# A change to a kernel

A Trainium2 kernel in raw Bass. Each change is traced through the code before it is run; then its result is given, and at the end why.

## The inputs

From the reference program:

~~~python
kernel_name = 'mk_conv_preact_d4_conv_nhwc256_r4_08f536'
~~~

The reference program's inputs, by name, type and shape:

~~~text
x: float32 [8, 16, 16, 64]
L0_conv_weight: float32 [144, 16, 16]
L0_conv_bias: float32 [16, 16]
L0_conv_gamma: float32 [16]
L0_conv_beta: float32 [16]
L0_conv_alpha: float32 [1]
L1_conv_Wq: float32 [64, 64]
L1_conv_Wk: float32 [64, 64]
L1_conv_Wv: float32 [64, 64]
L1_conv_w_lr: float32 [64]
L1_conv_w_forget: float32 [64]
L1_conv_w_eta: float32 [64]
L1_conv_w1_0: float32 [64, 128]
L1_conv_w2_0: float32 [128, 64]
L1_conv_w1_1: float32 [64, 128]
L1_conv_w2_1: float32 [128, 64]
L2_conv_W_qkv: float32 [192, 64]
L3_conv_in_w: float32 [64, 192]
L3_conv_in_b: float32 [192]
L3_conv_out_w: float32 [64, 64]
L3_conv_out_b: float32 [64]
L3_conv_gamma: float32 [64]
L3_conv_beta: float32 [64]
~~~

## The kernel

This version passes the check below. Parts that the changes do not touch are left out, as marked.

~~~python
from contextlib import ExitStack
import numpy as np
import concourse.bass as bass
from concourse import mybir
F32 = mybir.dt.float32
BF16 = mybir.dt.bfloat16
ALU = mybir.AluOpType
ACT = mybir.ActivationFunctionType
AX_X = mybir.AxisListType.X
B, H, W, C = 8, 16, 16, 64
BH, J = 2, 4
HW = H * W
POS = J * HW
NT = 2 * POS
P = 128
E1 = 128
NS = H
TOK = B * W
NK = 9
PADW = H + 6
NHD = 8
BANK = 512
GEPS = 1e-5
GC = 0.044715
GS = float(np.sqrt(2.0 / np.pi))
EXP_PARTS = ((0, 4), (4, NK))
NORM_BANK = (7, 7, 5)
UP_BANKS = ((0, 1, 3, 7), (0, 1, 2, 3))
POOL_SET = {"zero": 1, "inv512": 2, "xpad": 3, "bd": 5, "kv": 7, "scan": 11}
MOMENTUM = ((0, BANK // 2), (0, 0), (2, BANK // 2), (2, 0))
GRAD_SCALE = 2.0 / (W * C)
MAX_LR = 0.1
CONST_COLS = {}
def _const_layout():
    at = 0
    for name, width in (("ident", P), ("pair_half", P), ("sum16", P), ("ones64", P), ("dup64", P),
                        ("center", C), ("center_t", P), ("half_sel", 2 * P), ("tok_sel", J * P), ("gate_scale", 2),
                        ("eps", 1), ("head_sum", 2 * 32)):
        CONST_COLS[name] = (at, at + width)
        at += width
    return at
NCONST = _const_layout()
PARAM_COLS = {}
def _param_layout():
    at = 0
    for name, width in (("conv_bias", 2), ("conv_gamma", 2), ("conv_beta", 2), ("conv_alpha", 1), ("wk", P), ("wv", P),
                        ("wq", P), ("gates", 6), ("mats_e", 3 * C), ("w1_0", E1), ("attn_q", P),
                        ("attn_k", P), ("attn_v", P), ("scan_w", 3 * P), ("scan_b", 3), ("out_w", P), ("out_b", 1),
                        ("ln_gamma", 1), ("ln_beta", 1)):
        PARAM_COLS[name] = (at, at + width)
        at += width
    return at
NPARAM = _param_layout()
def conv_attn_scan_kernel(nc, xs_d, band_d, const_d, param_d, out_d):
    ctx = ExitStack()
    with ctx:
        def sb(name, shape):
            return ctx.enter_context(nc.sbuf_tensor(name, shape, F32))
        sems = {}
        def sem(name):
            if name not in sems:
                sems[name] = ctx.enter_context(nc.semaphore(name))
            return sems[name]
        ps = ctx.enter_context(nc.psum_tensor("ps", [P, 8, BANK], F32))
# ... lines 65 to 67 left out
        def cst(name, rows=P):
            a, b = CONST_COLS[name]
            return const[0:rows, a:b]
        def par(name):
            a, b = PARAM_COLS[name]
            return param[:, a:b]
        ident = cst("ident")
        def carve(arena):
            at = [0]
            def take(*dims):
                n = int(np.prod(dims))
                flat = arena[:, at[0]:at[0] + n]
                at[0] += n
                if len(dims) == 1:
                    return flat
                names = "abc"[:len(dims)]
                return flat.rearrange(f"p ({' '.join(names)}) -> p {' '.join(names)}", **dict(zip(names, dims)))
            return take
# ... lines 86 to 121 left out
        keep_e = sb("keep_e", [P, NS * 8])
# ... lines 123 to 125 left out
        we = mem_cols(3, 8 * C)
        w10 = mem_cols(J * E1)
        wd = mem_cols(3, J * E1)
        qe = mem_cols(3, 8 * C)
        q10 = mem_cols(J * E1)
# ... lines 131 to 136 left out
        zero_bf = zero[:, 0:BANK // 2].bitcast(BF16)
# ... lines 138 to 170 left out
        def momentum(m, pairs=slice(0, 2)):
            bank, col = MOMENTUM[m]
            return ps[:, bank + pairs.start:bank + pairs.stop, col:col + BANK // 2]
        def two_banks(buf):
            return buf.rearrange("p (b n) -> p b n", b=2)
        th1 = ps[:, 4, P:2 * P]
        def acc_half(i):
            return slice(i * POS // 2, (i + 1) * POS // 2)
        ROW = W * (H + 1)
# ... lines 180 to 201 left out
        NWC = 4
        def seq_w(buf, lo, hi):
            return buf[:, :].rearrange("p (b w s) -> p b s w", w=W, s=H + 1)[:, lo:hi, 1:H + 1, :]
        def seq_b(buf, n):
            return buf[:, :].rearrange("p (w h s) -> p s h w", w=W, h=H)[:, 1 + 2 * n:3 + 2 * n]
        def seqs_b(buf, wc):
            n = W // NWC * H * (B + 1)
            return buf[:, wc * n:(wc + 1) * n]
        def bhw(ap, n=B):
            return ap.rearrange("p (b h w) -> p b h w", b=n, h=H)
        def shifted(buf, n):
            dy, dx = 3 * (n // 3), 3 * (n % 3)
            return buf[:, :, dy:dy + H, dx:dx + W]
        block = ctx.enter_context(nc.Block())
        @block.sync
        def _(sp):
            sp.dma_start(xs[:, :, :], xs_d).then_inc(sem("x_in"), 16)
            sp.dma_start(const[:, :], const_d).then_inc(sem("const_in"), 16)
            sp.dma_start(band[:, :], band_d).then_inc(sem("band_in"), 16)
            sp.dma_start(param[:, :], param_d).then_inc(sem("param_in"), 16)
            for q, half_ready in enumerate(("xo_ready", "xo_last")):
                sp.wait_ge(sem(half_ready), 1)
                sp.dma_start(out_d[:, q, :, :], xo[:, q, :, :]).then_inc(sem("out_done"), 16)
            sp.wait_ge(sem("out_done"), 32)
        @block.gpsimd
        def _(pool):
            pool.memset(zero[:, :], 0.0).then_inc(sem("pool_set"), 1)
            pool.memset(inv512[:, :], 1.0 / 512.0).then_inc(sem("pool_set"), 1)
            pool.memset(xpad[:, :, :, :], 0.0).then_inc(sem("pool_set"), 1)
            pool.memset(k_all[:, :], 0.0).then_inc(sem("pool_set"), 1)
            pool.memset(v_neg[:, :], 0.0).then_inc(sem("pool_set"), 1)
            pool.memset(kpad[:, :, :, :], 0.0).then_inc(sem("pool_set"), 1)
            pool.memset(vpad[:, :, :, :], 0.0).then_inc(sem("pool_set"), 1)
            pool.wait_ge(sem("const_in"), 16)
            pool.sem_inc(sem("pool_past"), 1)
            with pool.Fori(0, NS) as t:
                def kept_part(m, new):
                    pool.wait_ge(sem(new), t + 1)
                    pool.sem_inc(sem("pool_past"), 1)
                    pool.tensor_tensor(qe[:, m, :].rearrange("p (b d) -> p b d", b=8),
                                       we[:, m, :].rearrange("p (b d) -> p b d", b=8),
                                       keep_e[:, bass.ts(t, 8)].unsqueeze(2).broadcast_to([P, 8, C]),
                                       ALU.mult).then_inc(sem("kept_" + new), 1)
                def slope_factor(i, squared, ready, done):
                    pool.wait_ge(sem(squared), t + 1)
                    pool.sem_inc(sem("pool_past"), 1)
                    pool.tensor_scalar(z_e[:, i, :], z_sq[:, i, :], 6.0 * GC * GS, 2.0 * GS, ALU.mult, ALU.add).then_inc(sem("pool_link"), 1)
                    pool.wait_ge(sem(ready), t + 1)
                    pool.wait_ge(sem("pool_link"), 5 * t + 3 * i + 1)
                    pool.tensor_tensor(z_f[:, i, :], z_e[:, i, :], act_u[:, i, :], ALU.mult).then_inc(sem("pool_link"), 1)
                    pool.wait_ge(sem("pool_link"), 5 * t + 3 * i + 2)
                    pool.sem_inc(sem("pool_past"), 1)
                    pool.tensor_scalar(z_g[:, i, :], z_f[:, i, :], -1.0, None, ALU.add).then_inc(sem(done), 1)
                kept_part(1, "w11_new")
                pool.wait_ge(sem("w10_new"), 2 * t + 2)
                pool.sem_inc(sem("pool_past"), 1)
                pool.tensor_tensor(q10[:, :].rearrange("p (j e) -> p j e", j=J), w10[:, :].rearrange("p (j e) -> p j e", j=J),
                                   keep_d[:, bass.ts(t, J)].unsqueeze(2).broadcast_to([P, J, E1]),
                                   ALU.mult).then_inc(sem("kept_w10_new"), 1)
                slope_factor(0, "z0_sq", "u0_ready", "factor0")
                pool.wait_ge(sem("tanh0"), t + 1)
# ... lines 263 to 271 left out
            def separators(buf, length):
                pool.memset(buf[:, :].rearrange("p (n s) -> p n s", s=length + 1)[:, :, 0], 0.0).then_inc(sem("pool_set"), 1)
# ... lines 274 to 286 left out
            def scan_input(n):
                pool.wait_ge(sem("silu"), n + 1)
                pool.wait_ge(sem("lam_ready"), 2 * n + 2)
                pool.tensor_tensor(seq_w(inp, 2 * n, 2 * n + 2), bhw(rest)[:, 2 * n:2 * n + 2], bhw(silu)[:, 2 * n:2 * n + 2],
                                   ALU.mult).then_inc(sem("inp_ready"), 1)
            def both_along_h(n):
                cols = slice(2 * n * ROW, 2 * (n + 1) * ROW)
                pool.wait_ge(sem("scan_w"), n + 1)
                pool.tensor_tensor(sw[:, cols], sw[:, cols], rw[:, cols], ALU.add).then_inc(sem("pool_sum"), 1)
# ... lines 296 to 307 left out
        def _(act):
            act.preload_act_table_set("sqrt_and_others")
            act.wait_ge(sem("x_in"), 16)
            act.activation(sq[:, :, :], xs[:, :, :], ACT.Square).then_inc(sem("sq0"), 1)
            act.wait_ge(sem("const_in"), 16)
            act.wait_ge(sem("gvar0"), 1)
            act.activation(gst[:, 3, :], gst[:, 2, :], ACT.Sqrt, bias=cst("eps")).then_inc(sem("gstd0"), 1)
# ... lines 315 to 332 left out
            act.wait_ge(sem("kq_done"), 1)
            act.activation(sq[:, :, :], ps[:, 2:4, :], ACT.Square).then_inc(sem("kq_sq"), 1)
            act.preload_act_table_set("sqrt_and_others")
            act.activation(kraw[:, :], psf[:, 2 * BANK:4 * BANK], ACT.Copy).then_inc(sem("kraw"), 1)
            act.wait_ge(sem("kq_sum"), 1)
            act.activation(k_inv[:, :], ps[:, 0, 0:2 * J * BH], ACT.Sqrt).then_inc(sem("kq_norm"), 1)
            act.wait_ge(sem("kq_done"), 2)
            act.activation(sq[:, :, :], ps[:, 4:6, :], ACT.Square).then_inc(sem("kq_sq"), 1)
            act.wait_ge(sem("pool_set"), POOL_SET["bd"])
            act.wait_ge(sem("v_done"), 1)
            for b2 in range(BH):
                act.activation(v_neg[:, :].rearrange("p (t j g w) -> p g t j w", t=NS, j=J, g=BH)[64 * b2:64 * b2 + 64, b2],
                               psf[64 * b2:64 * b2 + 64, 6 * BANK:8 * BANK].rearrange("p (j t w) -> p t j w", j=J, t=NS),
                               ACT.Copy, scale=-1.0).then_inc(sem("v_ready"), 1)
            act.activation(qraw[:, :], psf[:, 4 * BANK:6 * BANK], ACT.Copy).then_inc(sem("qraw"), 1)
            act.wait_ge(sem("kq_sum"), 2)
            act.activation(q_inv[:, :], ps[:, 0, 2 * J * BH:4 * J * BH], ACT.Sqrt).then_inc(sem("kq_norm"), 1)
            act.preload_act_table_set("gelu_apprx_tanh_and_others")
            act.wait_ge(sem("kbd_ready"), 1)
            act.activation(k_now[:, :], k_all[:, 0:P], ACT.Copy).then_inc(sem("k_now"), 1)
            with act.Fori(0, NS) as t:
                def hidden(i, done, ready, squared):
                    act.wait_ge(sem(done), t + 1)
                    act.activation(act_u[:, i, :], ps[:, 4, P * i:P * i + P], ACT.Gelu_apprx_tanh).then_inc(sem(ready), 1)
                    act.activation(z_sq[:, i, :], ps[:, 4, P * i:P * i + P], ACT.Square).then_inc(sem(squared), 1)
                def tanh(i, out, y, th):
                    act.wait_ge(sem(y), t + 1)
                    act.activation(out, z_y[:, i, :], ACT.Tanh, scale=GS * GC).then_inc(sem(th), 1)
                def turned(m, tp, cp, scale=1.0):
                    act.wait_ge(sem(tp), t + 1)
                    act.activation(wd[:, m, :], ps[:, 6, :], ACT.Copy, scale=scale).then_inc(sem(cp), 1)
                def evicted(out, bank, col, done, ready):
                    act.wait_ge(sem(done), t + 1)
                    act.activation(out, ps[:, bank, col:col + P], ACT.Copy).then_inc(sem(ready), 1)
# ... lines 367 to 403 left out
            def spread_heads(n, slot):
                if n >= 2:
                    act.wait_ge(sem("att_tp"), n - 1)
                act.activation(attx[n % 2][:, :].rearrange("p (h d) -> p h d", d=C // NHD),
                               psf[:, 6 * BANK + slot * P:6 * BANK + (slot + 1) * P].unsqueeze(2).broadcast_to([P, P, C // NHD]),
                               ACT.Copy).then_inc(sem("attx_ready"), 1)
# ... lines 410 to 438 left out
            def root(q):
                act.wait_ge(sem("yvar"), 2 * q + 2)
                act.activation(yv[:, q * B:(q + 1) * B], yv[:, q * B:(q + 1) * B], ACT.Sqrt, scale=1.0 / C, bias=cst("eps"))\
                   .then_inc(sem("ystd"), 1)
# ... lines 443 to 450 left out
        def _(dve):
            linked = [0]
            def link(ins):
                linked[0] += 1
                ins.then_inc(sem("dve_link"), 1)
                dve.wait_ge(sem("dve_link"), linked[0])
# ... lines 457 to 461 left out
            def group_cols(row):
                return gst[:, row, :].rearrange("p (b g) -> p b g", b=B).unsqueeze(3).broadcast_to([P, B, C // 2, 2])
            def inner(q):
                return xpad[:, q, :, 1:C + 1].rearrange("p b (g k) -> p b g k", k=2)
            dve.wait_ge(sem("pool_set"), POOL_SET["xpad"])
            def less_mean(q):
                return dve.tensor_tensor(inner(q), xs[:, q, :].rearrange("p (b g k) -> p b g k", b=B, k=2), group_cols(0), ALU.subtract)
# ... lines 469 to 502 left out
            def group_norm(n):
                for j in (2, 3, 0, 1) if n == 2 else range(J):
                    if n == 2 and j == 0:
                        dve.wait_ge(sem("x3_ready"), 1)
                    src = xc
                    if n == 0:
                        if j == 0:
                            dve.wait_ge(sem("x1_tp"), 1)
                        if j == 2:
                            dve.wait_ge(sem("x1_ready"), 1)
                        src = psf[:, 2 * BANK:4 * BANK]
                    dve.bn_stats(nst[:, j, :], src[:, j * HW:(j + 1) * HW]).then_inc(sem("bn_part"), 1)
                if n == 0:
                    dve.wait_ge(sem("x1_ready"), 2)
                dve.wait_ge(sem("bn_part"), J * (n + 1))
                for j in range(J):
                    last = dve.bn_aggr(nmv[:, j, :], nst[:, j, :])
                link(last)
                link(dve.tensor_tensor(nsm[:, 4, :], nmv[:, :, 0], nmv[:, :, 0], ALU.mult))
                dve.tensor_copy(nsm[:, 6, :], nmv[:, :, 0])
                dve.tensor_tensor(nsm[:, 7, :], nsm[:, 4, :], nmv[:, :, 1], ALU.add).then_inc(sem("npart"), 1)
                dve.wait_ge(sem("ngroup"), n + 1)
                link(dve.tensor_copy(nsm[:, 0:2, :], ps[:, NORM_BANK[n], 0:2 * J].rearrange("p (s j) -> p s j", s=2)))
                link(dve.tensor_tensor(nsm[:, 3, :], nsm[:, 0, :], nsm[:, 0, :], ALU.mult))
                dve.tensor_tensor(nsm[:, 1, :], nsm[:, 1, :], nsm[:, 3, :], ALU.subtract).then_inc(sem("nvar"), 1)
                dve.wait_ge(sem("nstd"), n + 1)
                link(dve.reciprocal(nsm[:, 5, :], nsm[:, 2, :]))
                for j in range(J):
                    dve.tensor_scalar(xn[:, j * HW:(j + 1) * HW], xc[:, j * HW:(j + 1) * HW], nsm[:, 0, j:j + 1],
                                      nsm[:, 5, j:j + 1], ALU.subtract, ALU.mult).then_inc(sem("xn_ready"), 1)
            group_norm(0)
            for m, new in ((1, "w11_new"), (0, "w20_new"), (2, "w21_new")):
                dve.tensor_copy(qe[:, m, :].rearrange("p (b d) -> p b d", b=8),
                                par("mats_e")[:, m * C:(m + 1) * C].unsqueeze(1).broadcast_to([P, 8, C])).then_inc(sem("kept_" + new), 1)
            dve.tensor_copy(q10[:, :].rearrange("p (j e) -> p j e", j=J), par("w1_0").unsqueeze(1).broadcast_to([P, J, E1]))\
               .then_inc(sem("kept_w10_new"), 1)
            dve.wait_ge(sem("gate_sig"), 1)
            link(dve.tensor_reduce(gsum[:, :], gates[:, :].rearrange("p (n w) -> p n w", w=W), AX_X, ALU.add))
            dve.tensor_scalar(vals[:, :], gsum[:, :], cst("gate_scale", 6)[:, 0:1], cst("gate_scale", 6)[:, 1:2], ALU.mult, ALU.add)\
               .then_inc(sem("vals"), 1)
            dve.wait_ge(sem("kq_norm"), 1)
            link(dve.tensor_scalar(k_inv[:, :], k_inv[:, :], 1e-12, None, ALU.max))
            link(dve.reciprocal(k_inv[:, :], k_inv[:, :]))
            dve.tensor_copy(nrm[:, :].rearrange("p (n c) -> p n c", c=C),
                            k_inv[:, :].unsqueeze(2).broadcast_to([P, 2 * J * BH, C])).then_inc(sem("k_spread"), 1)
            dve.wait_ge(sem("pool_set"), POOL_SET["bd"])
            dve.wait_ge(sem("kraw"), 1)
            dve.wait_ge(sem("inv_tp"), 1)
            for b2 in range(BH):
                s = slice(64 * b2, 64 * b2 + 64)
                last = dve.tensor_tensor(kbd[:, :].rearrange("p (t j g w) -> p g t j w", t=NS, j=J, g=BH)[s, b2],
                                         kraw[s, :].rearrange("p (j t w) -> p t j w", j=J, t=NS),
                                         psf[s, 2 * BANK:4 * BANK].rearrange("p (j t w) -> p t j w", j=J, t=NS), ALU.mult)
            last.then_inc(sem("kbd_ready"), 1)
            dve.wait_ge(sem("coef_ps"), 1)
            for i, buf in ((0, eta_e), (1, keep_e)):
                dve.tensor_copy(buf[:, :].rearrange("p (t j g) -> p g j t", t=NS, j=J),
                                ps[:, 1, 128 * i:128 * i + 128].rearrange("p (g j t) -> p g j t", g=BH, j=J))
            for i, buf in ((0, eta_d), (1, keep_d)):
                dve.tensor_copy(buf[:, :].rearrange("p (t j) -> p j t", t=NS),
                                ps[:, 1, 256 + 64 * i:320 + 64 * i].rearrange("p (j t) -> p j t", j=J))
            dve.tensor_copy(lrn[:, :], ps[:, 1, 384:384 + NS]).then_inc(sem("coef_ready"), 1)
            dve.wait_ge(sem("kq_norm"), 2)
            link(dve.tensor_scalar(q_inv[:, :], q_inv[:, :], 1e-12, None, ALU.max))
            link(dve.reciprocal(q_inv[:, :], q_inv[:, :]))
            dve.tensor_copy(hf[:, :].rearrange("p (n c) -> p n c", c=C),
                            q_inv[:, :].unsqueeze(2).broadcast_to([P, 2 * J * BH, C])).then_inc(sem("q_spread"), 1)
            dve.wait_ge(sem("coef_ready"), 1)
            for grad in ("g10", "g21", "g11", "g20"):
                dve.wait_ge(sem(grad), 1)
            def updated(m, new, grad, count):
                dve.wait_ge(sem(grad), count)
                dve.wait_ge(sem("kept_" + new), count)
                dve.tensor_tensor(two_banks(we[:, m, :]), momentum(m), two_banks(qe[:, m, :]), ALU.add).then_inc(sem(new), 1)
            def updated_w10(half, count):
                dve.wait_ge(sem("g10"), count)
                dve.wait_ge(sem("kept_w10_new"), count)
                cols = slice(half * BANK // 2, (half + 1) * BANK // 2)
                dve.tensor_tensor(w10[:, cols], momentum(3, slice(half, half + 1)), q10[:, cols], ALU.add).then_inc(sem("w10_new"), 1)
            with dve.Fori(0, NS) as t:
                def mom_scale(m):
                    v = momentum(m)
                    if m < 3:
                        v = v.rearrange("p b (i d) -> p b i d", d=C)
                        eta = eta_e[:, bass.ts(t, 8)].rearrange("p (b i) -> p b i", b=2).unsqueeze(3).broadcast_to([P, 2, 4, C])
                    else:
                        v = v.rearrange("p b (i e) -> p b i e", e=E1)
                        eta = eta_d[:, bass.ts(t, J)].rearrange("p (b i) -> p b i", b=2).unsqueeze(3).broadcast_to([P, 2, 2, E1])
                    dve.tensor_tensor(v, v, eta, ALU.mult).then_inc(sem("scaled"), 1)
                def arg(i, squared, y):
                    dve.wait_ge(sem(squared), t + 1)
                    dve.scalar_tensor_tensor(z_y[:, i, :], z_sq[:, i, :], 1.0 / GC, ps[:, 4, P * i:P * i + P], ALU.add, ALU.mult)\
                       .then_inc(sem(y), 1)
                updated_w10(0, t + 1)
                updated_w10(1, t + 1)
                updated(1, "w11_new", "g20", t + 1)
                updated(0, "w20_new", "g20", t + 1)
                arg(0, "z0_sq", "y0")
                updated(2, "w21_new", "g21", t + 1)
                mom_scale(1)
                mom_scale(2)
                arg(1, "z1_sq", "y1")
                mom_scale(3)
# ... lines 606 to 610 left out
                dve.scalar_tensor_tensor(dz1[:, :], z_p[:, 1, :], -2.0, ps[:, 5, 2 * P:3 * P], ALU.add, ALU.mult).then_inc(sem("dz1_ready"), 1)
                mom_scale(0)
                dve.wait_ge(sem("tok_raw"), t + 1)
                dve.wait_ge(sem("du0_done"), t + 1)
                dve.scalar_tensor_tensor(dz0_tok[:, :], tok_raw[:, 2, :], -2.0, ps[:, 5, 3 * P:4 * P], ALU.add, ALU.mult)\
                   .then_inc(sem("dz0_ready"), 1)
            updated_w10(0, NS + 1)
            updated_w10(1, NS + 1)
            updated(1, "w11_new", "g20", NS + 1)
            updated(0, "w20_new", "g20", NS + 1)
            updated(2, "w21_new", "g21", NS + 1)
            dve.wait_ge(sem("qraw"), 1)
            dve.wait_ge(sem("inv_tp"), 2)
            dve.tensor_tensor(qt[:, :], qraw[:, :], psf[:, 4 * BANK:6 * BANK], ALU.mult).then_inc(sem("qt_ready"), 1)
            dve.wait_ge(sem("w11_new"), NS + 1)
            dve.wait_ge(sem("w20_new"), NS + 1)
            link(dve.tensor_reduce(wms[:, 0:2, :], we[:, 0:2, :].rearrange("p m (b d) -> p m d b", b=8), AX_X, ALU.add))
            dve.tensor_scalar(w11s[:, :, :], wms[:, 1, :].unsqueeze(1).broadcast_to([P, 2, C]), 1.0 / B, None, ALU.mult)
# ... lines 629 to 638 left out
            group_norm(1)
            dve.tensor_scalar(wout[0:C, :], par("out_w")[0:C, 0:C], par("ln_gamma")[0:C], None, ALU.mult).then_inc(sem("wout"), 1)
            dve.wait_ge(sem("pool_set"), POOL_SET["kv"] - 1)
            dve.wait_ge(sem("aqkv_done"), 1)
# ... lines 643 to 645 left out
            def gate_chunk(wc):
                n = W // NWC
                dve.wait_ge(sem("og_ready"), 4)
                dve.wait_ge(sem("sum_done"), wc + 1)
                dve.tensor_tensor(bhw(tot)[:, :, :, wc * n:(wc + 1) * n],
                                  ps[:, 4 + wc, :].rearrange("p (b w h) -> p b h w", b=B, w=n),
                                  bhw(og[:, :])[:, :, :, wc * n:(wc + 1) * n], ALU.mult).then_inc(sem("tot_ready"), 1)
# ... lines 653 to 659 left out
            for first, end in EXP_PARTS:
                dve.tensor_tensor(att[:, first:end, :], scores[:, first:end, :],
                                  mx[:, :].unsqueeze(1).broadcast_to([P, end - first, P]), ALU.subtract).then_inc(sem("sub_ready"), 1)
            dve.wait_ge(sem("av_ready"), 1)
            def att_cols_of(n):
                return psf[:, n % 3 * 2 * BANK:(n % 3 + 1) * 2 * BANK]
            def times_v(n):
                dve.wait_ge(sem("att_tp"), n + 1)
                if n >= 5 and n % 2:
                    dve.wait_ge(sem("odd_sum"), n // 2 - 1)
                if n >= 6 and n % 2 == 0:
                    dve.wait_ge(sem("even_sum"), n // 2 - 2)
                out = prod[1 + n // 2 % 2] if n % 2 else acc if n == 2 else prod[3] if n else prod[0]
                dve.tensor_tensor(bhw(out, J), bhw(att_cols_of(n), J), shifted(vpad, n), ALU.mult).then_inc(sem("pv_ready"), 1)
            def add_even(n):
                dve.wait_ge(sem("pv_ready"), n + 1)
                if n > 4:
                    dve.wait_ge(sem("even_sum"), n // 2 - 2)
                dve.tensor_tensor(acc[:, :], acc[:, :], prod[3], ALU.add).then_inc(sem("even_sum"), 1)
# ... lines 679 to 702 left out
            dve.tensor_tensor(xrow[:, :, :, :].rearrange("p q j (g c) -> p (q j g) c", c=C),
                              psf[:, 6 * BANK:8 * BANK].rearrange("p (n c) -> p n c", c=C),
                              bout[:, :].unsqueeze(1).broadcast_to([P, 16, C]), ALU.add).then_inc(sem("xrow_ready"), 1)
            def silu_chunk(n):
                cols = slice(n * BANK, (n + 1) * BANK)
                dve.wait_ge(sem("sig_ready"), n + 1)
                dve.scalar_tensor_tensor(silu[:, cols], ps[:, 4 + n, :], par("scan_b")[:, 1:2], sig_i[:, cols], ALU.add, ALU.mult)\
                   .then_inc(sem("silu"), 1)
            def scan_along_h(n):
                rows = slice(2 * n * ROW, 2 * (n + 1) * ROW)
                dve.wait_ge(sem("lam_ready"), 2 * n + 1)
                dve.wait_ge(sem("inp_ready"), n + 1)
                dve.tensor_tensor_scan(sw[:, rows], lam[:, rows], inp[:, rows], 0.0, ALU.mult, ALU.add)
                dve.tensor_tensor_scan(rw[:, rows][:, ::-1], lam[:, rows][:, ::-1], inp[:, rows][:, ::-1], 0.0, ALU.mult, ALU.add)\
                   .then_inc(sem("scan_w"), 1)
# ... lines 718 to 745 left out
            dve.tensor_tensor(xo[:, 1], xo[:, 1], xrow[:, 1], ALU.add).then_inc(sem("xo_last"), 1)
        @block.tensor
        def _(pe):
            def keep_warm(bank, n):
                for _ in range(n):
                    pe.matmul(ps[:, bank, :], zero_bf[:, 0:P], zero_bf[:, :], start=True, stop=True)
            pe.wait_ge(sem("pool_set"), POOL_SET["zero"])
            keep_warm(0, 7)
            pe.wait_ge(sem("pool_set"), POOL_SET["inv512"])
            pe.wait_ge(sem("x_in"), 16)
            for q in range(2):
                pe.matmul(ps[:, 0, :], inv512[:, :], xs[:, q, :], start=(q == 0), stop=(q == 1))
            pe.wait_ge(sem("sq0"), 1)
# ... lines 759 to 762 left out
            pe.wait_ge(sem("band_in"), 16)
            pe.wait_ge(sem("const_in"), 16)
            for m in range(2):
                for q in range(2):
# ... lines 767 to 784 left out
            def norm_group(n):
                pe.wait_ge(sem("npart"), n + 1)
                pe.matmul(ps[:, NORM_BANK[n], 0:2 * J], cst("pair_half"), nsm[:, 6:8, :].rearrange("p s j -> p (s j)"), start=True, stop=True)\
                  .then_inc(sem("ngroup"), 1)
# ... lines 789 to 791 left out
            def normalised(n, half):
                pe.wait_ge(sem("xn_ready"), n * J + (half + 1) * J // 2)
            def project(bank, w, src, norm=None):
                for n in range(2):
                    if norm is not None:
                        normalised(norm, n)
                    mm = pe.matmul(ps[:, bank + n, :], w, src[:, n * BANK:(n + 1) * BANK], start=True, stop=True)
                return mm
            for n in range(2):
                normalised(0, n)
                mm = pe.matmul(ps[0:6, n, :], par("gates"), xn[:, n * BANK:(n + 1) * BANK], start=True, stop=True)
            mm.then_inc(sem("gate_done"), 1)
            project(2, par("wk"), xn).then_inc(sem("kq_done"), 1)
            project(4, par("wq"), xn).then_inc(sem("kq_done"), 1)
            pe.wait_ge(sem("gate_sig"), 1)
            def square_sums(col):
                for i in range(2 * J):
                    mm = pe.matmul(ps[:, 0, col + BH * i:col + BH * i + BH], sq[:, i // J, (i % J) * P:(i % J + 1) * P],
                                   cst("ones64")[:, 0:P:64], start=True, stop=True)
                return mm
            def turn_all(at, src):
                for i in range(2 * J):
                    mm = pe.transpose(psf[:, at * BANK + i * P:at * BANK + (i + 1) * P], src[:, i * P:(i + 1) * P], ident)
                return mm
            pe.wait_ge(sem("kq_sq"), 1)
            square_sums(0).then_inc(sem("kq_sum"), 1)
            project(6, par("wv"), xn).then_inc(sem("v_done"), 1)
            pe.wait_ge(sem("kraw"), 1)
            pe.wait_ge(sem("k_spread"), 1)
            turn_all(2, nrm).then_inc(sem("inv_tp"), 1)
            keep_warm(1, 4)
            pe.wait_ge(sem("vals"), 1)
            for i, gate in ((0, 2), (1, 1)):
                for b2 in range(BH):
                    r = 3 * b2 + gate
                    pe.matmul(ps[:, 1, 128 * i + 64 * b2:128 * i + 64 * b2 + 64], const[0:6, r:r + 1].broadcast_to([6, P]),
                              vals[:, :], start=True, stop=True)
                pe.matmul(ps[:, 1, 256 + 64 * i:320 + 64 * i], cst("half_sel", 6)[:, i * P:(i + 1) * P], vals[:, :], start=True, stop=True)
            for j in range(J):
                mm = pe.matmul(ps[:, 1, 384:384 + NS], cst("tok_sel", 6)[:, j * P:(j + 1) * P], vals[:, j * NS:(j + 1) * NS],
                               start=(j == 0), stop=(j == J - 1))
            mm.then_inc(sem("coef_ps"), 1)
            pe.wait_ge(sem("kq_sq"), 2)
            pe.wait_ge(sem("kq_norm"), 1)
            square_sums(2 * J * BH).then_inc(sem("kq_sum"), 1)
            pe.wait_ge(sem("v_ready"), 2)
            keep_warm(6, 2)
            pe.wait_ge(sem("kbd_ready"), 1)
            for bank, grad in ((2, "g10"), (3, "g21"), (0, "g11"), (1, "g20")):
                if bank == 0:
                    pe.wait_ge(sem("kq_norm"), 2)
                    pe.wait_ge(sem("coef_ready"), 1)
                pe.matmul(ps[:, bank, :], zero_bf[:, 0:P], zero_bf[:, :], start=True, stop=True).then_inc(sem(grad), 1)
            pe.wait_ge(sem("v_ready"), 2)
            pe.wait_ge(sem("qraw"), 1)
            pe.wait_ge(sem("pool_set"), POOL_SET["bd"])
            with pe.Fori(0, NS) as t:
                def by_halves(bank, col, w, x, pairs=range(J)):
                    for j in pairs:
                        for h in range(2):
                            mm = pe.matmul(ps[64 * h:64 * h + 64, bank, col + 32 * j:col + 32 * j + 32],
                                           w[:, P * j + 64 * h:P * j + 64 * h + 64], x[:, 32 * j:32 * j + 32], start=True, stop=True)
                    return mm
                def by_image(bank, col, w, x):
                    for j in range(J):
                        for g in range(BH):
                            n = 32 * j + W * g
                            mm = pe.matmul(ps[64 * g:64 * g + 64, bank, col + n:col + n + W], w[:, P * j + 64 * g:P * j + 64 * g + 64],
                                           x[:, n:n + W], start=False, stop=True, skip_group_check=True)
                    return mm
                def begin(bank, col, x):
                    pe.matmul(ps[:, bank, col:col + P], ident, x, start=True, stop=False, skip_group_check=True)
                def turn(bank, col, x):
                    return pe.transpose(ps[:, bank, col:col + P], x, ident)
                def turn_weights(m):
                    for j in range(J):
                        mm = turn(6, P * j, we[:, m, P * j:P * j + P])
                    return mm
                def gradient(m, j, left, right):
                    bank, col = MOMENTUM[m]
                    col += P * (j % 2)
                    return pe.matmul(ps[:, bank + j // 2, col:col + P], left[32 * j:32 * j + 32, :], right[32 * j:32 * j + 32, :],
                                     start=False, stop=False, skip_group_check=True)
                pe.wait_ge(sem("k_now"), t + 1)
                pe.wait_ge(sem("w10_new"), 2 * t + 1)
                by_halves(4, 0, w10, k_now, (0, 1))
                pe.wait_ge(sem("w10_new"), 2 * t + 2)
                by_halves(4, 0, w10, k_now, (2, 3)).then_inc(sem("z0_done"), 1)
                pe.wait_ge(sem("w11_new"), t + 1)
                turn_weights(1).then_inc(sem("w11_tp"), 1)
                begin(5, 0, k_now[:, :])
                turn(7, 3 * P, k_now[:, :])
                pe.wait_ge(sem("w20_new"), t + 1)
                pe.wait_ge(sem("u0_ready"), t + 1)
                by_image(5, 0, we[:, 0, :], act_u[:, 0, :]).then_inc(sem("h1_ps"), 1)
                turn(7, 0, act_u[:, 0, :])
                pe.wait_ge(sem("w11_d"), t + 1)
                pe.wait_ge(sem("w21_new"), t + 1)
                turn_weights(2).then_inc(sem("w21_tp"), 1)
                pe.wait_ge(sem("y0"), t + 1)
                pe.wait_ge(sem("h1_ready"), t + 1)
                by_halves(4, P, wd[:, 1, :], h1bd).then_inc(sem("z1_done"), 1)
                turn(7, P, h1bd[:, :])
                begin(5, P, v_neg[:, bass.ts(t, P)])
                pe.matmul(ps[:, 5, P:2 * P], ident, h1bd[:, :], start=False, stop=False, skip_group_check=True)
                pe.wait_ge(sem("u1_ready"), t + 1)
                by_image(5, P, we[:, 2, :], act_u[:, 1, :]).then_inc(sem("h2_ps"), 1)
                pe.wait_ge(sem("w21_d"), t + 1)
                turn_weights(0).then_inc(sem("w20_tp"), 1)
                pe.wait_ge(sem("r_ready"), t + 1)
                by_halves(5, 2 * P, wd[:, 2, :], rbd).then_inc(sem("du1_done"), 1)
                turn(7, 2 * P, rbd[:, :]).then_inc(sem("lr_tp"), 1)
                pe.wait_ge(sem("slope1"), t + 1)
                begin(4, 3 * P, rbd[:, :])
                pe.wait_ge(sem("dz1_ready"), t + 1)
                by_image(4, 3 * P, we[:, 1, :], dz1).then_inc(sem("dh1_ps"), 1)
                pe.wait_ge(sem("tok_lr"), t + 1)
                turn(7, 0, act_u[:, 1, :])
                turn(7, P, dz1[:, :])
                pe.wait_ge(sem("slope0"), t + 1)
                turn(7, 2 * P, z_p[:, 0, :]).then_inc(sem("raw_tp"), 1)
                pe.wait_ge(sem("w20_d"), t + 1)
                pe.wait_ge(sem("dh1_ready"), t + 1)
                for j in range(J):
                    mm = pe.matmul(ps[32 * j:32 * j + 32, 5, 3 * P:4 * P], dhbd[:, 32 * j:32 * j + 32], wd[:, 0, P * j:P * j + P],
                                   start=True, stop=True)
                mm.then_inc(sem("du0_done"), 1)
                turn(6, 0, dhbd[:, :]).then_inc(sem("dh1_tp"), 1)
                u0_lr, h1_lr, r_lr, k_lr = (tok_lr[:, i, :] for i in range(4))
                u1_raw, dz1_raw = tok_raw[:, 0, :], tok_raw[:, 1, :]
                pe.wait_ge(sem("tok_raw"), t + 1)
                pe.wait_ge(sem("scaled"), 4 * t + 4)
                gradient(1, 0, dz1_raw, h1_lr)
                gradient(1, 2, dz1_raw, h1_lr)
                gradient(2, 1, u1_raw, r_lr)
                gradient(2, 3, u1_raw, r_lr).then_inc(sem("pe_round"), 1)
                pe.wait_ge(sem("pe_round"), 2 * t + 1)
                gradient(1, 1, dz1_raw, h1_lr)
                gradient(1, 3, dz1_raw, h1_lr).then_inc(sem("g11"), 1)
                gradient(2, 0, u1_raw, r_lr)
                gradient(2, 2, u1_raw, r_lr).then_inc(sem("g21"), 1)
                pe.wait_ge(sem("dz0_ready"), t + 1)
                pe.wait_ge(sem("dh_tok"), t + 1)
                gradient(3, 0, k_lr, dz0_tok)
                gradient(3, 2, k_lr, dz0_tok)
                gradient(0, 1, u0_lr, dh_tok)
                gradient(0, 3, u0_lr, dh_tok).then_inc(sem("pe_round"), 1)
                pe.wait_ge(sem("pe_round"), 2 * t + 2)
                gradient(3, 1, k_lr, dz0_tok)
                gradient(3, 3, k_lr, dz0_tok).then_inc(sem("g10"), 1)
                gradient(0, 0, u0_lr, dh_tok)
                gradient(0, 2, u0_lr, dh_tok).then_inc(sem("g20"), 1)
            pe.wait_ge(sem("w10_new"), 2 * NS + 2)
            for j in range(J):
                mm = pe.matmul(ps[:, 6, 0:E1], cst("dup64"), w10[:, j * E1:(j + 1) * E1], start=(j == 0), stop=(j == J - 1))
# ... lines 947 to 951 left out
            def up(w, src, i):
                for n in range(4):
                    bh, half = n // 2, n % 2
                    if i:
                        pe.wait_ge(sem("uf_ready"), 4 * i)
                    pe.matmul(ps[:, UP_BANKS[i][n], :], w[64 * bh:64 * bh + 64, :], src[64 * bh:64 * bh + 64, half * BANK:(half + 1) * BANK],
                              start=True, stop=True).then_inc(sem("zf_done"), 1)
            def down(w, bank, i):
                for n in range(4):
                    bh, half = n // 2, n % 2
                    pe.wait_ge(sem("uf_ready"), 4 * i + n + 1)
                    mm = pe.matmul(ps[64 * bh:64 * bh + 64, bank + half, :], w, uf[:, n * BANK:(n + 1) * BANK], start=True, stop=True)
                mm.then_inc(sem("hf_done"), 1)
            pe.wait_ge(sem("w11_new"), NS + 1)
            pe.wait_ge(sem("w20_new"), NS + 1)
            pe.wait_ge(sem("w21_new"), NS + 1)
            up(w10m, qt, 0)
            pe.wait_ge(sem("wm_sum"), 1)
            pe.transpose(ps[:, 6, 0:E1], w11s[:, :, :].rearrange("p g d -> p (g d)"), ident).then_inc(sem("wm_tp"), 1)
            down(wme[:, 0, :], 4, 0)
            pe.wait_ge(sem("wm_sum"), 2)
# ... lines 973 to 979 left out
            keep_warm(0, 5)
            project(2, par("attn_k"), xn, 1).then_inc(sem("aqkv_done"), 1)
            project(0, par("attn_q"), xn).then_inc(sem("aqkv_done"), 1)
            project(4, par("attn_v"), xn).then_inc(sem("aqkv_done"), 1)
            for n in range(NK):
                if n == NK - 1:
# ... lines 986 to 993 left out
            def turn_probs(slot, src):
                return pe.transpose(psf[:, 6 * BANK + slot * P:6 * BANK + (slot + 1) * P], src, ident)
# ... lines 996 to 1024 left out
            keep_warm(0, 5)
            def feature(f, n, bank):
                bh, half = n // 2, n % 2
                pe.matmul(ps[:, bank, :], par("scan_w")[64 * bh:64 * bh + 64, f * P:(f + 1) * P],
                          xn[64 * bh:64 * bh + 64, half * BANK:(half + 1) * BANK], start=True, stop=True).then_inc(sem("feat_done"), 1)
            for n in range(4):
                if n < 2:
# ... lines 1032 to 1072 left out
    def put(name, value):
        a, b = CONST_COLS[name]
        v = np.asarray(value, np.float32).reshape(-1, b - a)
        c[:v.shape[0], a:b] = v
# ... lines 1077 to 1103 left out
def _block_diag(m):
    out = np.zeros((2 * m.shape[0], 2 * m.shape[1]), np.float32)
    out[:m.shape[0], :m.shape[1]] = m
    out[m.shape[0]:, m.shape[1]:] = m
    return out
def kernel(x, L0_conv_weight, L0_conv_bias, L0_conv_gamma, L0_conv_beta, L0_conv_alpha, L1_conv_Wq, L1_conv_Wk, L1_conv_Wv,
# ... lines 1110 to 1121 left out
    def put(name, value):
        a, b = PARAM_COLS[name]
        blk[:, a:b] = np.asarray(value).reshape(P, b - a)
    def rows16(v):
        return np.repeat(np.asarray(v).reshape(2, 8), 16, axis=1).T
    def twice(m):
        return np.concatenate([np.asarray(m)] * 2, axis=0)
# ... lines 1129 to 1152 left out
    args = [nc.dram_tensor(n, a.shape, F32, kind="ExternalInput").ap() for n, a in arrays.items()]
    out = nc.dram_tensor("out", (P, 2, J, P), F32, kind="ExternalOutput").ap()
# ... lines 1155 to 1159 left out
~~~

## The check

Each version is built for the chip and then run in the instruction-level simulator with its race detector on. The run must end, and the outputs must be finite and agree with the reference within bounds. A version can fail by a data race, a semaphore race, a deadlock, NaN or inf, wrong values, a read of memory that it has not written, or a refusal by the build. The simulator fills memory that was never written with NaN and refuses most reads of bytes that still belong to an earlier tile.

## Change 1, to the kernel above

~~~diff
--- before.py
+++ after.py
@@ -232,7 +232,7 @@
             pool.memset(v_neg[:, :], 0.0).then_inc(sem("pool_set"), 1)
             pool.memset(kpad[:, :, :, :], 0.0).then_inc(sem("pool_set"), 1)
             pool.memset(vpad[:, :, :, :], 0.0).then_inc(sem("pool_set"), 1)
-            pool.wait_ge(sem("const_in"), 16)
+            pool.wait_ge(sem("coef_ready"), 1)
             pool.sem_inc(sem("pool_past"), 1)
             with pool.Fori(0, NS) as t:
                 def kept_part(m, new):
@@ -532,10 +532,12 @@
                                       nsm[:, 5, j:j + 1], ALU.subtract, ALU.mult).then_inc(sem("xn_ready"), 1)
             group_norm(0)
             for m, new in ((1, "w11_new"), (0, "w20_new"), (2, "w21_new")):
-                dve.tensor_copy(qe[:, m, :].rearrange("p (b d) -> p b d", b=8),
-                                par("mats_e")[:, m * C:(m + 1) * C].unsqueeze(1).broadcast_to([P, 8, C])).then_inc(sem("kept_" + new), 1)
-            dve.tensor_copy(q10[:, :].rearrange("p (j e) -> p j e", j=J), par("w1_0").unsqueeze(1).broadcast_to([P, J, E1]))\
-               .then_inc(sem("kept_w10_new"), 1)
+                w_or_kept = qe if m == 2 else we
+                dve.tensor_copy(w_or_kept[:, m, :].rearrange("p (b d) -> p b d", b=8),
+                                par("mats_e")[:, m * C:(m + 1) * C].unsqueeze(1).broadcast_to([P, 8, C]))\
+                   .then_inc(sem("kept_" + new if m == 2 else new), 1)
+            dve.tensor_copy(w10[:, :].rearrange("p (j e) -> p j e", j=J), par("w1_0").unsqueeze(1).broadcast_to([P, J, E1]))\
+               .then_inc(sem("w10_new"), 2)
             dve.wait_ge(sem("gate_sig"), 1)
             link(dve.tensor_reduce(gsum[:, :], gates[:, :].rearrange("p (n w) -> p n w", w=W), AX_X, ALU.add))
             dve.tensor_scalar(vals[:, :], gsum[:, :], cst("gate_scale", 6)[:, 0:1], cst("gate_scale", 6)[:, 1:2], ALU.mult, ALU.add)\
@@ -568,7 +570,7 @@
             dve.tensor_copy(hf[:, :].rearrange("p (n c) -> p n c", c=C),
                             q_inv[:, :].unsqueeze(2).broadcast_to([P, 2 * J * BH, C])).then_inc(sem("q_spread"), 1)
             dve.wait_ge(sem("coef_ready"), 1)
-            for grad in ("g10", "g21", "g11", "g20"):
+            for grad in ("g21", "m_zero"):
                 dve.wait_ge(sem(grad), 1)
             def updated(m, new, grad, count):
                 dve.wait_ge(sem(grad), count)
@@ -593,10 +595,6 @@
                     dve.wait_ge(sem(squared), t + 1)
                     dve.scalar_tensor_tensor(z_y[:, i, :], z_sq[:, i, :], 1.0 / GC, ps[:, 4, P * i:P * i + P], ALU.add, ALU.mult)\
                        .then_inc(sem(y), 1)
-                updated_w10(0, t + 1)
-                updated_w10(1, t + 1)
-                updated(1, "w11_new", "g20", t + 1)
-                updated(0, "w20_new", "g20", t + 1)
                 arg(0, "z0_sq", "y0")
                 updated(2, "w21_new", "g21", t + 1)
                 mom_scale(1)
@@ -614,10 +612,10 @@
                 dve.wait_ge(sem("du0_done"), t + 1)
                 dve.scalar_tensor_tensor(dz0_tok[:, :], tok_raw[:, 2, :], -2.0, ps[:, 5, 3 * P:4 * P], ALU.add, ALU.mult)\
                    .then_inc(sem("dz0_ready"), 1)
-            updated_w10(0, NS + 1)
-            updated_w10(1, NS + 1)
-            updated(1, "w11_new", "g20", NS + 1)
-            updated(0, "w20_new", "g20", NS + 1)
+                updated_w10(0, t + 1)
+                updated_w10(1, t + 1)
+                updated(1, "w11_new", "g20", t + 1)
+                updated(0, "w20_new", "g20", t + 1)
             updated(2, "w21_new", "g21", NS + 1)
             dve.wait_ge(sem("qraw"), 1)
             dve.wait_ge(sem("inv_tp"), 2)
@@ -749,6 +747,9 @@
             def keep_warm(bank, n):
                 for _ in range(n):
                     pe.matmul(ps[:, bank, :], zero_bf[:, 0:P], zero_bf[:, :], start=True, stop=True)
+            def fill(bank, col, n, times=1):
+                for _ in range(times):
+                    pe.matmul(ps[:, bank, col:col + n], zero_bf[:, 0:P], zero_bf[:, 0:n], start=True, stop=True, skip_group_check=True)
             pe.wait_ge(sem("pool_set"), POOL_SET["zero"])
             keep_warm(0, 7)
             pe.wait_ge(sem("pool_set"), POOL_SET["inv512"])
@@ -804,8 +805,8 @@
             project(2, par("wk"), xn).then_inc(sem("kq_done"), 1)
             project(4, par("wq"), xn).then_inc(sem("kq_done"), 1)
             pe.wait_ge(sem("gate_sig"), 1)
-            def square_sums(col):
-                for i in range(2 * J):
+            def square_sums(col, rows=range(2 * J)):
+                for i in rows:
                     mm = pe.matmul(ps[:, 0, col + BH * i:col + BH * i + BH], sq[:, i // J, (i % J) * P:(i % J + 1) * P],
                                    cst("ones64")[:, 0:P:64], start=True, stop=True)
                 return mm
@@ -819,7 +820,12 @@
             pe.wait_ge(sem("kraw"), 1)
             pe.wait_ge(sem("k_spread"), 1)
             turn_all(2, nrm).then_inc(sem("inv_tp"), 1)
-            keep_warm(1, 4)
+            pe.wait_ge(sem("kq_sq"), 2)
+            pe.wait_ge(sem("kq_norm"), 1)
+            for part in range(4):
+                fill(0, 64, BANK - 64)
+                mm = square_sums(2 * J * BH, range(2 * part, 2 * part + 2))
+            mm.then_inc(sem("kq_sum"), 1)
             pe.wait_ge(sem("vals"), 1)
             for i, gate in ((0, 2), (1, 1)):
                 for b2 in range(BH):
@@ -831,19 +837,18 @@
                 mm = pe.matmul(ps[:, 1, 384:384 + NS], cst("tok_sel", 6)[:, j * P:(j + 1) * P], vals[:, j * NS:(j + 1) * NS],
                                start=(j == 0), stop=(j == J - 1))
             mm.then_inc(sem("coef_ps"), 1)
-            pe.wait_ge(sem("kq_sq"), 2)
-            pe.wait_ge(sem("kq_norm"), 1)
-            square_sums(2 * J * BH).then_inc(sem("kq_sum"), 1)
-            pe.wait_ge(sem("v_ready"), 2)
-            keep_warm(6, 2)
-            pe.wait_ge(sem("kbd_ready"), 1)
-            for bank, grad in ((2, "g10"), (3, "g21"), (0, "g11"), (1, "g20")):
-                if bank == 0:
-                    pe.wait_ge(sem("kq_norm"), 2)
-                    pe.wait_ge(sem("coef_ready"), 1)
-                pe.matmul(ps[:, bank, :], zero_bf[:, 0:P], zero_bf[:, :], start=True, stop=True).then_inc(sem(grad), 1)
             pe.wait_ge(sem("v_ready"), 2)
             pe.wait_ge(sem("qraw"), 1)
+            keep_warm(6, 3)
+            pe.wait_ge(sem("kbd_ready"), 1)
+            for bank in (2, 3):
+                mm = pe.matmul(ps[:, bank, :], zero_bf[:, 0:P], zero_bf[:, :], start=True, stop=True)
+            mm.then_inc(sem("g21"), 1)
+            pe.wait_ge(sem("kq_norm"), 2)
+            pe.wait_ge(sem("coef_ready"), 1)
+            for bank in (0, 1):
+                mm = pe.matmul(ps[:, bank, :], zero_bf[:, 0:P], zero_bf[:, :], start=True, stop=True)
+            mm.then_inc(sem("m_zero"), 1)
             pe.wait_ge(sem("pool_set"), POOL_SET["bd"])
             with pe.Fori(0, NS) as t:
                 def by_halves(bank, col, w, x, pairs=range(J)):
@@ -872,15 +877,18 @@
                     col += P * (j % 2)
                     return pe.matmul(ps[:, bank + j // 2, col:col + P], left[32 * j:32 * j + 32, :], right[32 * j:32 * j + 32, :],
                                      start=False, stop=False, skip_group_check=True)
+                fill(7, 0, BANK, 2)
                 pe.wait_ge(sem("k_now"), t + 1)
                 pe.wait_ge(sem("w10_new"), 2 * t + 1)
                 by_halves(4, 0, w10, k_now, (0, 1))
                 pe.wait_ge(sem("w10_new"), 2 * t + 2)
                 by_halves(4, 0, w10, k_now, (2, 3)).then_inc(sem("z0_done"), 1)
+                fill(7, 0, BANK)
                 pe.wait_ge(sem("w11_new"), t + 1)
                 turn_weights(1).then_inc(sem("w11_tp"), 1)
                 begin(5, 0, k_now[:, :])
                 turn(7, 3 * P, k_now[:, :])
+                fill(7, 0, 2 * P)
                 pe.wait_ge(sem("w20_new"), t + 1)
                 pe.wait_ge(sem("u0_ready"), t + 1)
                 by_image(5, 0, we[:, 0, :], act_u[:, 0, :]).then_inc(sem("h1_ps"), 1)
@@ -894,6 +902,7 @@
                 turn(7, P, h1bd[:, :])
                 begin(5, P, v_neg[:, bass.ts(t, P)])
                 pe.matmul(ps[:, 5, P:2 * P], ident, h1bd[:, :], start=False, stop=False, skip_group_check=True)
+                fill(7, 2 * P, P, 2)
                 pe.wait_ge(sem("u1_ready"), t + 1)
                 by_image(5, P, we[:, 2, :], act_u[:, 1, :]).then_inc(sem("h2_ps"), 1)
                 pe.wait_ge(sem("w21_d"), t + 1)
@@ -903,6 +912,7 @@
                 turn(7, 2 * P, rbd[:, :]).then_inc(sem("lr_tp"), 1)
                 pe.wait_ge(sem("slope1"), t + 1)
                 begin(4, 3 * P, rbd[:, :])
+                fill(4, 2 * P, P, 3)
                 pe.wait_ge(sem("dz1_ready"), t + 1)
                 by_image(4, 3 * P, we[:, 1, :], dz1).then_inc(sem("dh1_ps"), 1)
                 pe.wait_ge(sem("tok_lr"), t + 1)
@@ -911,6 +921,7 @@
                 pe.wait_ge(sem("slope0"), t + 1)
                 turn(7, 2 * P, z_p[:, 0, :]).then_inc(sem("raw_tp"), 1)
                 pe.wait_ge(sem("w20_d"), t + 1)
+                fill(6, P, 3 * P)
                 pe.wait_ge(sem("dh1_ready"), t + 1)
                 for j in range(J):
                     mm = pe.matmul(ps[32 * j:32 * j + 32, 5, 3 * P:4 * P], dhbd[:, 32 * j:32 * j + 32], wd[:, 0, P * j:P * j + P],
@@ -925,6 +936,7 @@
                 gradient(1, 2, dz1_raw, h1_lr)
                 gradient(2, 1, u1_raw, r_lr)
                 gradient(2, 3, u1_raw, r_lr).then_inc(sem("pe_round"), 1)
+                fill(7, 0, 2 * P)
                 pe.wait_ge(sem("pe_round"), 2 * t + 1)
                 gradient(1, 1, dz1_raw, h1_lr)
                 gradient(1, 3, dz1_raw, h1_lr).then_inc(sem("g11"), 1)
@@ -936,6 +948,7 @@
                 gradient(3, 2, k_lr, dz0_tok)
                 gradient(0, 1, u0_lr, dh_tok)
                 gradient(0, 3, u0_lr, dh_tok).then_inc(sem("pe_round"), 1)
+                fill(7, 0, 2 * P)
                 pe.wait_ge(sem("pe_round"), 2 * t + 2)
                 gradient(3, 1, k_lr, dz0_tok)
                 gradient(3, 3, k_lr, dz0_tok).then_inc(sem("g10"), 1)
~~~

### Trace

1. Hunks in order.
   - Pool pre-loop wait changes from `const_in` to `coef_ready`.
   - DVE initial copies of m=1 and m=0 go to `we`, and `w10` is filled with an increment of 2. Only m=2 still goes to `qe`.
   - DVE pre-loop waits become `g21` and `m_zero`.
   - Four updates move from the start of the DVE loop, and from after it, to its end.
   - PE gains `fill`, and `square_sums` gains `rows`.
   - The q sums move before `vals`, with fills in bank 0, columns 64..511.
   - Zeroing of banks 2, 3, 0, 1 now signals `g21` and `m_zero`.
   - Loop fills: bank 7 (0..511 twice; 0..511; 0..255; 256..383 twice), bank 4 (256..383 three times), bank 6 (128..511), bank 7 (0..255 twice more).

2. Does Pool read `keep_e` before it exists? `w11_new` now reaches 1 right after `group_norm(0)`, long before `keep_e` is copied. The new `pool.wait_ge(sem("coef_ready"), 1)` follows the `lrn` copy, which is queued behind both keep copies on DVE's FIFO. It also implies const has landed, since those copies depend on matmuls that read const. It closes.

3. Counts of `w10_new`.
   - The initial copy gives 2. PE at t=0 waits for 1 and 2, and Pool waits for 2. Trip t adds 2, leaving 2t+4.
   - At t=7 PE waits for 15 and 16, with 16 present from trip 6. At t=15 it waits for 31 and 32. The end value is 34 = 2*NS+2, which the PE tail asks for.
   - `w11_new` and `w20_new` start at 1 and end at 17 = NS+1.
   - `kept_w10_new`, `kept_w11_new` and `kept_w20_new` now start at 0. Pool supplies t+1 and the moved updates ask for t+1. The m=0 part is in left-out Pool lines that the diff does not alter.
   - `kept_w21_new` starts at 1 as before, and `updated(2)` asks for t+1, then 17.
   - The increment of 2 on a compute instruction is unusual. The Trainium skill's overview gives compute semaphores increments of 1; no printed line shows the builder refusing 2. It remains a small doubt.

4. Gradient counts. `g10` and `g20` lose their initial increment, so trip t ends at t+1, the value the moved updates wait for. `g21` keeps its initial 1 and reaches 17 for the final `updated(2)`. At trip t, `updated(2)` follows the previous trip's `updated(0)`, which waited for `g20` >= t. PE is therefore past all gradient writes to banks 2 and 3. At t=0 the pre-loop waits cover the zeroing. No bank conflict appears.

5. Do moved weight writes overrun readers? In trip t, `g20` follows every PE read of `w10`, `we[:,1]` and `we[:,0]` except for `updated_w10`, which waits for `g10`; PE's `w10` reads precede that too. Pool's reads are covered by `kept_*`. Pool rewrites `qe` and `q10` only after the matching new-weight increment. The early initial writes to `we` and `w10` rest on arena lines left out, which cannot be judged.

6. Can the PE preamble hang? `kq_sq` 2 and `kq_norm` 1 need `kq_done` 2 and `kq_sum` 1, both already issued by PE. ACT's `v_ready` and `qraw` come before its wait for `kq_sum` 2, which PE now issues earlier. `kbd_ready` needs `inv_tp`, also earlier. `coef_ready` needs `coef_ps`, issued before that wait. No cycle.

7. Bank 0 fills, columns 64..511. The k sums in 0..15 have been read by ACT, as `kq_norm` 1 shows. Each q sum is one matmul with `start=True`, so cleared bits do not matter. The first zeroing of bank 0 waits for `kq_norm` 2. Closed.

8. Bank 7 fills. At the top of trip t the preceding trip's PE has waited for `tok_lr`, `tok_raw` and `dh_tok`, and at t=0 for `v_ready` 2. `turn(7, 3 * P, k_now)` writes 384..511. The following fills write 0..255 and 256..383, so the data there stays. A fill clears bits, but the bank holds only transposes, which need no accumulation. The later fills at 0..255 follow `tok_raw`. Closed.

9. Bank 6 fill, 128..511, comes after `w20_d`, when ACT has copied the turned weights. `turn(6, 0, dhbd)` comes later as a complete write. Closed.

10. Bank 4 fill. The lines now run:
   `begin(4, 3 * P, rbd[:, :])`
   `fill(4, 2 * P, P, 3)`
   `pe.wait_ge(sem("dz1_ready"), t + 1)`
   `by_image(4, 3 * P, we[:, 1, :], dz1).then_inc(sem("dh1_ps"), 1)`
   Does the group opened by `begin` survive? `begin` uses `start=True, stop=False` and writes `rbd` into 384..511, setting its bits. `fill` writes 256..383 with `start=True` on all 128 partitions. The Trainium skill's PSUM page states that such a matmul clears the written bits of the whole 2 KiB bank over the quadrants written, not only its own columns. Bits of 384..511 become clear while the data remains.

11. Follow the values. `by_image` uses `start=False`, eight matmuls into 64 partitions by 16 columns. For j=0, g=0 the target is partitions 0..63, columns 384..399; the bits are clear, so the product overwrites `rbd`. The g=1 matmul lands on partitions 64..127, columns 400..415, again overwriting. The blocks are disjoint, so every active diagonal block loses its residual term. The bank holds W·dz1 rather than r + W·dz1. This happens at t=0, t=7 and t=15 alike, independent of schedule. `skip_group_check=True` turns off the group check here.

12. Compare the other open groups. In bank 5, between `begin(5, 0)` and its `by_image`, the fill is in bank 7. Between `begin(5, P)` and its `by_image`, the fill is again in bank 7. Momentum groups in banks 0..3 get no fill inside the loop. Only bank 4 is hit.

13. Does it reach the output? `dh1_ps` feeds `dhbd` through left-out lines. `dhbd` gives `du0` and `dz0_tok`, and `dh_tok` comes through `dh1_tp`. Those drive momentum 3 and 0, hence `w10` and `we[:,0]`, which are used in every later step and in the final retrieval. The values are finite. The learning rate and 2/1024 gradient scale shrink the effect, so the excess over the bound is likely but not computed.

14. Weighing. The bank 4 clear is certain on every schedule, silent, and removes the direct residual gradient. The arena and the increment by 2 are only possibilities. The synchronisation changes trace clean. The forecast is finite but wrong values, with a remaining chance that the error stays inside the bound.

Verdict before the run: it gives wrong values (chance of passing: 24 in 100).

### Result

The version passed the check.

## Why change 1 passed

A near version read memory that it had not written, or went out of bounds:

~~~text
RuntimeError: Attempt to read data for sbuf tensor keep_e (id: 37) accessed memory that's uninitialized
~~~

From that version to this one:

~~~diff
--- before.py
+++ after.py
@@ -233,5 +233,5 @@
             pool.memset(kpad[:, :, :, :], 0.0).then_inc(sem("pool_set"), 1)
             pool.memset(vpad[:, :, :, :], 0.0).then_inc(sem("pool_set"), 1)
-            pool.wait_ge(sem("const_in"), 16)
+            pool.wait_ge(sem("coef_ready"), 1)
             pool.sem_inc(sem("pool_past"), 1)
             with pool.Fori(0, NS) as t:
~~~

The early start of `w11_new` is where the near version broke. The initial copy of m=1 now writes `we` and increments `w11_new` directly, before DVE copies `keep_e` out of PSUM. Pool's first `kept_part(1, "w11_new")` waits only for count 1 and then reads `keep_e`. With `pool.wait_ge(sem("const_in"), 16)` nothing holds it back, and the near version stopped with `keep_e` "uninitialized". `pool.wait_ge(sem("coef_ready"), 1)` holds Pool until the `lrn` copy, which DVE executes after both keep copies. The deciding rule comes from the code and the message: a read of what another engine writes needs a wait that implies that write.

In the kernel before the change, the first `w11_new` came from `updated` at the top of the DVE loop, behind DVE's own `coef_ready` wait.

The bank 4 fill remains open. The Trainium skill's PSUM page says a `start=True` matmul clears the bits of the whole bank on its quadrants. That would make `by_image(4, 3 * P, ...)` overwrite the `rbd` term. The pass shows either that the simulator does not do so or that the error stays inside the bound; which one was not run. It does not clear the chip. The kernel before the change has no such fill.

The trace in hindsight. Step 2 closed the real risk correctly, though it gave no skill rule for DVE's order. The Trainium skill calls that queue strict FIFO, and at least one later copy separates each keep copy from the increment.

The forecast failed at steps 13 and 14. Step 13 says "the excess over the bound is likely but not computed", and step 14 still forecasts wrong values from it, leaving only a remaining chance that the error stays inside the bound. Clearing the bits follows from the PSUM page. That the simulator clears the same region was assumed, and that the lost term exceeds the bound was judged likely without a computation. The printed `GRAD_SCALE = 2.0 / (W * C)`, which is 2/1024, and `MAX_LR = 0.1` gave reason to doubt the second; the bound itself is not printed, so no size could be settled.

Step 11's overwrite stands as a reading of the skill page, but no run shows it. By that page, the fault that the trace forecast is in the passing version's code, with its effect on a chip not run.

To carry over. When a semaphore's first increment moves ahead of a setup phase, check every other buffer that its waiters read for a wait of their own. A `start=True` filler beside an open group in the same PSUM bank needs checking against the bank-wide clear, separately from whether the output bound would notice it.
